# A change to a kernel

A Trainium2 kernel in raw Bass. Each change is traced through the code before it is run; then its result is given, and at the end why.

## The inputs

From the reference program:

~~~python
kernel_name = 'mk_xattn_ffn_d1_seqx_r8_363d4e'
~~~

The reference program's inputs, by name, type and shape:

~~~text
x: float32 [8, 128, 128]
ctx_1024: float32 [8, 128, 128]
L0_xattn_Wq: float32 [128, 128]
L0_xattn_bq: float32 [128]
L0_xattn_Wk: float32 [128, 128]
L0_xattn_bk: float32 [128]
L0_xattn_Wv: float32 [128, 128]
L0_xattn_bv: float32 [128]
L0_xattn_Wo: float32 [128, 128]
L0_xattn_bo: float32 [128]
L0_ffn_wq: float32 [128, 128]
L0_ffn_wk: float32 [128, 128]
L0_ffn_wv: float32 [128, 128]
L0_ffn_wo: float32 [128, 128]
L0_ffn_w1: float32 [128, 512]
L0_ffn_w2: float32 [512, 128]
L0_ffn_w3: float32 [128, 512]
L0_ffn_attn_norm_w: float32 [128]
L0_ffn_ff_norm_w: float32 [128]
L0_ffn_moe_norm_w: float32 [128]
L0_ffn_router_w: float32 [128, 8]
L0_ffn_ew1: float32 [8, 128, 128]
L0_ffn_ew2: float32 [8, 128, 128]
L0_ffn_ew3: float32 [8, 128, 128]
~~~

## The kernel

This version passes the check below. Parts that the changes do not touch are left out, as marked.

~~~python
from contextlib import ExitStack
import concourse.bass as bass
from concourse import mybir
F32 = mybir.dt.float32
F32R = mybir.dt.float32r
BF16 = mybir.dt.bfloat16
ALU = mybir.AluOpType
ACT = mybir.ActivationFunctionType
AX_X = mybir.AxisListType.X
P = 128
D = 128
H = 16
DK = D // H
FF = 512
NE = 8
EH = 128
EPS = 1e-5
SCALE = 1.0 / float(DK) ** 0.5
MASKED = -1e30
TERMS = 3
# ... lines 21 to 29 stand in the diff
ROWS = ("bv", "bo", "attn_w", "ff_w", "moe_w")
def build(nc, x, ctxT, proj_a, proj_b, row_vectors, gate, up_, down, out):
    B = x.shape[0]
    NI = 2 * B
    NP = B // 2
    NC = B // 4
    NJ = FF // P + NE
    ND = FF // P
    with ExitStack() as ctx:
# ... lines 39 to 44 left out
        x_sb = sb("x_sb", [P, B, D])
        xn = sb("xn", [P, B, D])
        x2 = sb("x2", [P, B, D])
        xn2 = sb("xn2", [P, B, D])
        hh = xn
        xh = sb("xh", [P, B, D])
# ... lines 51 to 54 left out
        hT = ctxT_sb[:, 0:4 * P].rearrange("p (a n) -> p a n", a=2)
# ... lines 56 to 59 left out
        q_parts = sb("q_parts", [P, 2, TERMS, 2 * P], BF16)
        k_parts = sb("k_parts", [P, 2, 2 * TERMS - 1, 2 * P], BF16)
        q_stack = sb("q_stack", [P, NP, H, 2 * P], BF16)
        k_stack = sb("k_stack", [P, NP, H, 2 * P], BF16)
        v_aug = sb("v_aug", [P, B, H, DK + 1])
# ... lines 65 to 83 left out
        ones_row = sb("ones_row", [2, 2 * P], BF16)
        ident = sb("ident", [P, P])
        ident_bf = sb("ident_bf", [P, P], BF16)
        causal_bf = sb("causal_bf", [P, P], BF16)
# ... lines 88 to 95 left out
        rows = {name: rows_sb[:, n, :] for n, name in enumerate(ROWS)}
        gate_w = sb("gate_w", [P, NJ * P])
        up_w = sb("up_w", [P, NJ * P])
# ... lines 99 to 102 left out
        down_w = sb("down_w", [P, NJ, D])
        logits = sb("logits", [P, B, NE])
        rt = sb("rt", [P, 6, 4, NE])
        rmx = sb("rmx", [P, 2, 4])
        cmp = sb("cmp", [P, 2, 4, NE, NE])
        before = sb("before", [P, NE, NE])
# ... lines 109 to 113 left out
        late = q_stack[:, 0, :, :].rearrange("p h n -> p (h n)").bitcast(F32)
# ... lines 115 to 119 left out
        o_ps = pb("o_ps", [P, 4 * P])
        oT_ps = pb("oT_ps", [P, 4 * P])
        m_ps = pb("m_ps", [P, 4 * P])
        f_ps = pb("f_ps", [P, 4 * P])
# ... lines 124 to 126 left out
        scratch = nc.dram_tensor("parts_dram", (2 * NP, 1 + TERMS, P, TERMS * 2 * P), BF16, kind="Internal").ap()
# ... lines 128 to 131 left out
        ld_rows = sem("ld_rows")
        ld_up = sem("ld_up")
        ld_down = sem("ld_down")
        consts = sem("consts")
        c_zero = sem("c_zero")
        row_set = sem("row_set")
        k_ones = sem("k_ones")
        ones_set = sem("ones_set")
# ... lines 140 to 143 left out
        ln1_ready = sem("ln1_ready")
        xbo_ready = sem("xbo_ready")
# ... lines 146 to 155 left out
        q_split = sem("q_split")
        k_split = sem("k_split")
        k_wrap = sem("k_wrap")
        q_out = sem("q_out")
        k_out = sem("k_out")
        stack = [sem(f"stack{f}") for f in range(2 * NP)]
        v_ps = sem("v_ps")
        v_ready = sem("v_ready")
# ... lines 164 to 169 left out
        maxrow_ready = sem("maxrow_ready")
        maxrow_in = [sem("maxrow_in0"), sem("maxrow_in1")]
        sk_ready = sem("sk_ready")
# ... lines 173 to 180 left out
        onT_sb = sem("onT_sb")
        wo_ready = sem("wo_ready")
        wo_read = sem("wo_read")
        st2 = sem("st2")
        ss_a = sem("ss_a")
        rr_a = sem("rr_a")
        awn_done = sem("awn_done")
        h_ready = sem("h_ready")
        hT_psr = sem("hT_psr")
        hT_sb = sem("hT_sb")
        hsplit = sem("hsplit")
        xh_ready = sem("xh_ready")
        wsplit = sem("wsplit")
        rt_shift = sem("rt_shift")
        rt_exp = sem("rt_exp")
# ... lines 196 to 211 left out
        stored = sem("stored")
# ... lines 213 to 216 left out
        def in_stack(b):
            return b // 2, slice(P * (b % 2), P * (b % 2 + 1))
        def front_of(slot):
            if slot in (1, 3):
                return 2 + slot // 2
            p, odd = divmod(slot - 2 - LAG_POST, 2)
            return NP + p if not odd and 0 <= p < NP else None
        def hfront_of(slot):
            p, odd = divmod(slot - B - GAP - 2 - LAG_POST, 2)
            return p if not odd and 0 <= p < NP else None
        def router_of(slot):
            for c in range(NC):
# ... lines 229 to 252 stand in the diff
        @block.sync
        def _(sp):
            x_v = x.rearrange("b s d -> s b d")
            sp.dma_start(x_sb[:, 0:2, :], x_v[:, 0:2, :]).then_inc(ld_x[0], 16)
# ... lines 257 to 306 stand in the diff
                    b = 4 * c + 2 * t
                    sp.dma_start(out.rearrange("b s d -> s b d")[:, b:b + 2, :], y_out[:, b:b + 2, :])\
                        .then_inc(stored, 16)
            sp.wait_ge(stored, 16 * 2 * NC)
        @block.gpsimd
        def _(pool):
            chain = [0]
            def link(ins):
                chain[0] += 1
                ins.then_inc(pool_chain, 1)
                pool.wait_ge(pool_chain, chain[0])
# ... lines 318 to 320 left out
            pool.affine_select(out=ident[:, :], in_=ident[:, :], compare_op=ALU.not_equal, fill=1.0, base=0,
                               pattern=[[-1, P]], channel_multiplier=1).then_inc(consts, 1)
# ... lines 323 to 327 left out
            def split_k(f):
                pool.wait_ge(k_sb, f + 1)
                if f >= 2:
                    pool.wait_ge(k_out, 16 * (f - 1))
                s, r, t = qk[:, f % 2, 1], resid[:, 1], k_parts[:, f % 2]
                link(pool.tensor_tensor(r, s, t[:, 0], ALU.subtract))
                pool.tensor_scalar(t[:, 1], r, 1.0, 0.0, ALU.mult, ALU.add).then_inc(k_split, 1)
                pool.wait_ge(k_split, 2 * f + 1)
                pool.tensor_tensor(t[:, 2], r, t[:, 1], ALU.subtract).then_inc(k_split, 1)
            def split_x(f):
                pool.wait_ge(xnT_sb, f + 1)
                c, src = pair_cols(f - NP), inT[:, f % 2, :]
                link(pool.tensor_scalar(xn2T_hi[:, c], src, 1.0, 0.0, ALU.mult, ALU.add))
                pool.tensor_tensor(xn2T_lo[:, c], src, xn2T_hi[:, c].bitcast(F32), ALU.subtract)\
                    .then_inc(xsplit, 1)
            def split_h(p):
                pool.wait_ge(hT_sb, p + 1)
                c = pair_cols(p)
                link(pool.tensor_scalar(hT_hi[:, c], hT[:, p % 2], 1.0, 0.0, ALU.mult, ALU.add))
                pool.tensor_tensor(hT_lo[:, c], hT[:, p % 2], hT_hi[:, c].bitcast(F32), ALU.subtract)\
# ... lines 348 to 353 stand in the diff
                        .then_inc(wsplit, 1)
            def rstd2(b):
                pool.wait_ge(ln2_stats, b + 1)
                pool.tensor_tensor(rstd[:, 1, b:b + 1], ve[:, 1, b:b + 1], half_neg[:, b:b + 1], ALU.pow)\
                    .then_inc(ln2_rstd, 1)
            def rms(kind, t):
                link(pool.tensor_scalar(ms[:, kind, t], ss[:, kind, t], 1.0 / D, EPS, ALU.mult, ALU.add))
                return pool.tensor_tensor(rr[:, kind, t], ms[:, kind, t], half_neg[:, t], ALU.pow)
            def mask(i, q):
                pool.wait_ge(exp_done, NQ * i + q + 1)
# ... lines 364 to 420 stand in the diff
                for t in range(4):
                    pool.wait_ge(y1_mul, 4 * c + t + 1)
                    pool.tensor_tensor(y1[:, t, :], y1[:, t, :], xh[:, 4 * c + t, :], ALU.add)\
                        .then_inc(y1_ready, 1)
                for t in range(0, 4, 2):
                    pool.wait_ge(ss_m, 4 * c + t + 2)
                    rms(2, slice(4 * c + t, 4 * c + t + 2)).then_inc(rr_m, 1)
        @block.scalar
        def _(act):
            act.dma_start(pa[:, :], proj_a).then_inc(ld_pa, 16)
            act.dma_start(rows_sb[:, :, :].rearrange("p r d -> p (r d)"),
                          bass.AP(tensor=row_vectors.tensor, offset=row_vectors.offset,
                                  ap=[[0, P], [1, len(ROWS) * D]])).then_inc(ld_rows, 16)
            act.dma_start(pb_[:, :], proj_b).then_inc(ld_pb, 16)
            def evac_xnT(f):
                act.wait_ge(xnT_ps, f + 1)
                if f >= 2:
                    act.wait_ge(v_ps, f - 1)
                if f >= NP + 2:
                    act.wait_ge(xsplit, f - NP - 1)
                act.copy(inT[:, f % 2, :], f_ps[:, 0:2 * P]).then_inc(xnT_sb, 1)
# ... lines 442 to 447 left out
            def evac_k(f):
                act.wait_ge(k_ps if f < 2 else q_ps, f + 1)
                if f >= 2:
                    act.wait_ge(k_split, 2 * (f - 1))
                    act.wait_ge(k_wrap, f - 1)
                    act.wait_ge(k_out, 16 * (f - 1))
                evac_part(f, 1, front_k_ps(f), bk_sb, k_parts[:, f % 2, 0]).then_inc(k_sb, 1)
            def evac_q(f):
                act.wait_ge(q_ps, f + 1)
                if f >= 2:
                    act.wait_ge(q_split, f - 1)
                    act.wait_ge(q_out, 16 * (f - 1))
                evac_part(f, 0, f_ps[:, 0:2 * P], bq_sb, q_parts[:, f % 2, 0]).then_inc(q_sb, 1)
            def exps(i, q):
                act.wait_ge(sk_ready, NQ * i + q + 1)
                if i >= 2:
                    act.wait_ge(pv_done, NQ * (i - 1))
                act.activation(probs[:, i % 2, QH * P * q:QH * P * (q + 1)], s_kq[:, bank(q)], ACT.Exp,
                               scale=SCALE).then_inc(exp_done, 1)
            def take_maxrow(i):
                act.wait_ge(maxT_ready, i + 1)
                if i >= 2:
                    act.wait_ge(maxrow_in[i % 2], 16 * (i // 2))
                act.copy(maxrow[:, i % 2, :], m_ps[0:2 * H, 0:P]).then_inc(maxrow_ready, 1)
            def evac_o(i):
                act.wait_ge(pv_done, NQ * (i + 1))
                if i >= 2:
                    act.wait_ge(oT_ready, 2 * (i - 1))
                act.copy(o_sb[:, i % 2, :], o_ps[:, :]).then_inc(o_out, 1)
            def evac_onT(i):
                act.wait_ge(onT_ready, i + 1)
                if i >= 2:
                    act.wait_ge(wo_ready, i - 1)
                act.copy(o_normT[:, i % 2, :], m_ps[:, 0:P]).then_inc(onT_sb, 1)
            def attn_out(i):
# ... lines 483 to 485 left out
                    act.wait_ge(awn_done, b - 1)
                act.copy(aw[:, i % 2, :], m_ps[:, 0:P]).then_inc(wo_read, 1)
                act.wait_ge(wo_read, i + 1)
# ... lines 489 to 500 stand in the diff
                    act.wait_ge(g_ready, J - 1)
                act.activation(sil[:, J % 2, :], hu_ps[J % 2][:, 0:4 * P], ACT.Silu).then_inc(silu_done, 1)
            def square(kind, src, done, c, t):
                if 4 * c + t:
                    act.wait_ge(done, 4 * c + t)
                act.activation(junk[:, :], src[:, t, :], ACT.Square,
                               accum_out=ss[:, kind, 4 * c + t:4 * c + t + 1]).then_inc(done, 1)
            def moe_squares(c):
                act.wait_ge(ss_f, 4 * (c + 1))
                for t in range(4):
                    act.wait_ge(acc_step, 4 * (NE * (c + 1) - 1) + t + 1)
                    square(2, moe, ss_m, c, t)
            def ff_block(J):
                c, j = divmod(J, NJ)
# ... lines 515 to 517 left out
                if j == ND + 1:
                    act.wait_ge(dense_ready, c + 1)
                    if c:
                        act.wait_ge(y1_mul, 4 * c)
                    act.copy(f_sb[:, :, :].rearrange("p t d -> p (t d)"), d_ps[:, :]).then_inc(dense_sb, 1)
                    act.wait_ge(dense_sb, c + 1)
# ... lines 524 to 567 stand in the diff
        @block.tensor
        def _(pe):
            def need(sems, count):
                for s in sems:
                    pe.wait_ge(s, count)
            def front_in(f):
                if f == 1:
                    pe.wait_ge(q_sb, 1)
                if f >= 2:
                    pe.wait_ge(v_ready, f)
                src = xn if f < NP else xn2
                pe.wait_ge(ln1_ready if f < NP else ln2_ready, 2 * (f % NP) + 2)
# ... lines 580 to 582 left out
            def front_k(f):
# ... lines 584 to 591 left out
                w, src = (wts["wkT"], ctxT_sb[:, pair_cols(f)]) if f < NP else (wts["fwk"], inT[:, f % 2, :])
                pe.matmul(front_k_ps(f), w[:, :], src, start=True, stop=True).then_inc(k_ps, 1)
            def front_q(f):
                pe.wait_ge(xnT_sb, f + 1)
                w = wts["wqT"] if f < NP else wts["fwq"]
                pe.matmul(f_ps[:, 0:2 * P], w[:, :], inT[:, f % 2, :], start=True, stop=True).then_inc(q_ps, 1)
            def front_v(f):
# ... lines 599 to 605 left out
                for t in range(2):
                    src = ctxT_sb[:, cols(2 * f + t)] if f < NP else inT[:, f % 2, cols(t)]
# ... lines 608 to 613 left out
            def scores_for_max(i, q):
                u = NQ * i + q
                if q == 0 and i % 2 == 0:
                    pe.wait_ge(stack[i // 2], 16 * 2 * TERMS)
# ... lines 618 to 622 left out
                if causal:
                    pe.matmul(o, ident_bf[:, :],
                              causal_bf[:, :].rearrange("p (a k) -> p a k", a=1).broadcast_to([P, QH, P]),
                              start=True, stop=False, skip_group_check=True)
                for n in range(QH):
                    h = QH * q + n
# ... lines 629 to 642 stand in the diff
                u = NQ * i + q
                if u == 0:
                    pe.wait_ge(k_ones, 16)
# ... lines 646 to 651 left out
                for n in range(QH):
                    h = QH * q + n
                    mm = pe.matmul(o[:, cols(n)], k_stack[0:SROWS + 2, p, h, c], q_stack[0:SROWS + 2, p, h, c],
                                   start=True, stop=True)
                mm.then_inc(sk_ready, 1)
            def probs_v(i, q):
                b, u = i % B, NQ * i + q
                if u == 0:
                    pe.wait_ge(ones_set, 2)
                if q == 0:
                    pe.wait_ge(v_ready, i // 2 + 1)
                if q == 0 and i >= 1:
                    pe.wait_ge(o_out, i)
                if i >= B:
                    pe.wait_ge(masked, u - NQ * B + 1)
                else:
                    pe.wait_ge(exp_done, u + 1)
                for n in range(QH):
                    h = QH * q + n
                    mm = pe.matmul(o_ps[32 * n:32 * n + DK + 1, cols(q)], v_aug[:, b, h, :],
                                   probs[:, i % 2, cols(h)], start=True, stop=True)
                mm.then_inc(pv_done, 1)
            def o_transpose(i, half):
                pe.wait_ge(o_out, i + 1)
                if i == 0:
                    pe.wait_ge(k_sb, 2)
                if i >= 1:
                    pe.wait_ge(on_ready, i)
# ... lines 680 to 694 stand in the diff
                pe.wait_ge(v_ready, 2 * NP)
                if p >= 1:
                    pe.wait_ge(hT_sb, p)
                pe.wait_ge(h_ready, 2 * p + 2)
                for t in range(2):
                    mm = pe.transpose(f_ps[:, cols(t)], hh[:, 2 * p + t, :], ident[:, :])
                mm.then_inc(hT_psr, 1)
            pe.wait_ge(consts, 1)
            front_in(0)
            front_k(0)
            front_q(0)
# ... lines 706 to 710 left out
            pe.wait_ge(consts, 3)
# ... lines 712 to 741 left out
            def down_expert(c, e):
                k = NE * c + e
                pe.wait_ge(g_ready, NJ * c + ND + e + 1)
                if k < 2:
                    pe.wait_ge((on_ready, wo_read)[k], NI)
                else:
                    pe.wait_ge(acc_step, 4 * (k - 1))
                for t in range(4):
                    mm = pe.matmul(e_ps[k % 2][:, cols(t)], g_exp[:, k % 2, cols(t)], down_w[:, ND + e, :],
                                   start=True, stop=True)
                mm.then_inc(down_ready, 1)
            def ff_block(J):
                c, j = divmod(J, NJ)
                up(J)
                if c and j == 0:
                    down_expert(c - 1, NE - 1)
                if j == ND:
                    down_dense(c)
# ... lines 760 to 795 stand in the diff
        @block.vector
        def _(dve):
            chain = [0]
            def link(ins):
                chain[0] += 1
                ins.then_inc(dve_chain, 1)
                dve.wait_ge(dve_chain, chain[0])
            def ln1_stats(p):
                dve.wait_ge(ld_x[min(p, 1)], 16)
                for b in (2 * p, 2 * p + 1):
                    link(dve.bn_stats(stats[:, 0, b, :], x_sb[:, b, :]))
                    dve.bn_aggr(mv[:, 0, b, :], stats[:, 0, b, :]).then_inc(ln_stats, 1)
            def ln1_apply(p):
                dve.wait_ge(ln_rstd, p + 1)
                for b in (2 * p, 2 * p + 1):
                    dve.tensor_scalar(xn[:, b, :], x_sb[:, b, :], mv[:, 0, b, 0:1], rstd[:, 0, b:b + 1],
                                      ALU.subtract, ALU.mult).then_inc(ln1_ready, 1)
            def split_q(f, step):
# ... lines 814 to 827 left out
            def wrap_k(f):
                dve.wait_ge(k_split, 2 * f + 1)
                if f >= 2:
                    dve.wait_ge(k_out, 16 * (f - 1))
                dve.tensor_copy(k_parts[:, f % 2, TERMS:], k_parts[:, f % 2, 0:TERMS - 1]).then_inc(k_wrap, 1)
            def take_v(f):
                dve.wait_ge(v_ps, f + 1)
                b = 2 * (f % NP)
                src = front_v_ps(f)[:, 0:2 * P].rearrange("p (b h d) -> p b h d", b=2, h=H)
                dst = v_aug[:, b:b + 2, :, 0:DK]
                if f < NP:
                    if f == 0:
                        dve.wait_ge(ld_rows, 16)
                    for t in range(2):
                        ins = dve.tensor_tensor(dst[:, t], src[:, t],
# ... lines 843 to 848 left out
            def maxima(i, q):
                dve.wait_ge(sq_ready, NQ * i + q + 1)
                dve.tensor_reduce(negmax[:, i % 2, QH * q:QH * (q + 1)],
                                  s_qk[:, bank(q)].rearrange("p (h k) -> p h k", h=QH), AX_X, ALU.max,
                                  negate=True).then_inc(max_done, 1)
            def split_max(i, part):
# ... lines 855 to 863 left out
            def reciprocal(i):
# ... lines 865 to 867 left out
            def normalise(i):
# ... lines 869 to 875 left out
            def residual(b):
                dve.wait_ge(wo_ready, b + 1)
                dve.wait_ge(xbo_ready, b + 1)
                dve.tensor_tensor(x2[:, b, :], m_ps[:, 0:P], x_sb[:, b, :], ALU.add).then_inc(wo_read, 1)
            def ln2_stats_step(b, step):
                if step == 0:
                    dve.wait_ge(wo_read, b + 1)
                    dve.bn_stats(stats[:, 1, b, :], x2[:, b, :]).then_inc(st2, 1)
                if step == 1:
                    dve.wait_ge(st2, 2 * b + 1)
                    dve.bn_aggr(mv[:, 1, b, :], stats[:, 1, b, :]).then_inc(st2, 1)
                if step == 2:
                    dve.wait_ge(st2, 2 * b + 2)
                    dve.tensor_scalar(ve[:, 1, b:b + 1], mv[:, 1, b, 1:2], EPS, None, ALU.add)\
                        .then_inc(ln2_stats, 1)
            def ln2_apply(b):
# ... lines 892 to 898 stand in the diff
                    .then_inc(awn_done, 1)
                dve.wait_ge(awn_done, b + 1)
                dve.tensor_tensor(hh[:, b, :], awn[:, b % 2, :], xn2[:, b, :], ALU.add).then_inc(h_ready, 1)
            def route_shift(c):
                lg = logits[:, 4 * c:4 * c + 4, :]
                dve.wait_ge(v_ready, NP + 2 * c + 2)
                if c:
                    dve.wait_ge(rt_shift, c)
                link(dve.tensor_reduce(rmx[:, 0, :], lg, AX_X, ALU.max))
                dve.tensor_tensor(rt[:, 2 + c], lg, wide(rmx[:, 0, :]), ALU.subtract).then_inc(rt_shift, 1)
            def wide(v):
                return v.rearrange("p (t a) -> p t a", a=1).broadcast_to([P, 4, NE])
            def route_gates(c):
                dve.wait_ge(rt_exp, c + 1)
                if c:
                    dve.wait_ge(gates_ready, c)
                dve.wait_ge(consts, 4)
# ... lines 916 to 930 left out
            def gated(J):
                c, j = divmod(J, NJ)
                dve.wait_ge(silu_done, J + 1)
                if j < ND:
# ... lines 935 to 938 left out
                    dst = g_dense[:, j, :]
                else:
# ... lines 941 to 945 left out
                    dst = g_exp[:, k % 2, :]
                dve.tensor_tensor(dst, sil[:, J % 2, :], hu_ps[J % 2][:, 4 * P:8 * P], ALU.mult)\
                    .then_inc(g_ready, 1)
            def add_expert(c, e):
# ... lines 950 to 955 left out
                for t in range(4):
                    g = gates[:, 4 * c + t, e:e + 1]
                    src = e_ps[k % 2][:, cols(t)]
# ... lines 959 to 977 left out
            def ff_block(J):
# ... lines 979 to 986 left out
                if j == ND + 4:
                    if c == 0:
                        dve.wait_ge(xh_ready, B)
                    dve.wait_ge(rr_f, c + 1)
                    if c:
                        dve.wait_ge(y_ready, 4 * c)
                    for t in range(4):
                        dve.scalar_tensor_tensor(out=y1[:, t, :], in0=f_sb[:, t, :],
# ... lines 995 to 1013 stand in the diff
            ln1_stats(3)
# ... lines 1015 to 1061 stand in the diff
            finish(NC - 1)
def kernel(**inputs):
    import numpy as _np
    import concourse.bacc as _bacc
# ... lines 1066 to 1069 left out
    xa = {n: a["L0_xattn_" + n] for n in ("Wq", "bq", "Wk", "bk", "Wv", "bv", "Wo", "bo")}
# ... lines 1071 to 1087 left out
    args = [nc.dram_tensor(name, v.shape, _mybir.dt.from_np(v.dtype), kind="ExternalInput").ap()
# ... lines 1089 to 1093 left out
~~~

## The check

Each version is built for the chip and then run in the instruction-level simulator with its race detector on. The run must end, and the outputs must be finite and agree with the reference within bounds. A version can fail by a data race, a semaphore race, a deadlock, NaN or inf, wrong values, a read of memory that it has not written, or a refusal by the build. The simulator fills memory that was never written with NaN and refuses most reads of bytes that still belong to an earlier tile.

## Change 1, to the kernel above

~~~diff
--- before.py
+++ after.py
@@ -21,9 +21,7 @@
 SROWS = TERMS * TERMS * DK
 QH = 4
 NQ = H // QH
-FRONT_IN, FRONT_QK, FRONT_V = 2, 3, 0
-LAG_EXP, LAG_POST = 2, 4
-LAG_PV = 4 * LAG_EXP + 2
+LAG_POST = 4
 GAP = 1
 PROJ_A = ("wqT", "wkT", "bq", "bk")
 PROJ_B = ("wvT", "woT", "fwq", "fwk", "fwv", "fwo", "router")
@@ -229,24 +227,33 @@
                 if slot == 2 + LAG_POST + 4 * c + 3:
                     return c
             return None
-        SLOTS = NI + GAP + LAG_POST + 1
+        SLOTS = NI + GAP + LAG_POST + 2
         def item_at(slot):
             if 0 <= slot < B:
                 return slot
             return slot - GAP if B + GAP <= slot < NI + GAP else None
-        def quarter_at(unit):
-            i = item_at(unit // NQ)
-            return None if i is None else (i, unit % NQ)
+        def cross_at(slot, odd=None):
+            i = item_at(slot)
+            return i if i is not None and i < B and odd in (None, i % 2) else None
+        def self_at(slot):
+            i = item_at(slot)
+            return i if i is not None and i >= B else None
+        def self_front_of(slot):
+            f = front_of(slot)
+            return f if f is not None and f >= NP else None
+        def at(stage, which, *args):
+            if which is not None:
+                stage(which, *args)
+        def early(table, slot, place):
+            return table.get((slot - NI - GAP, place))
+        PE_EARLY = {(1, 1): 0, (2, 0): 1, (2, 2): 2, (3, 0): 3, (3, 2): 4, (4, 0): 5, (4, 2): 6}
+        ACT_EARLY = {(1, 1): 0, (2, 0): 1, (2, 1): 2, (3, 0): 3, (3, 1): 4, (4, 0): 5, (4, 1): 6}
+        DVE_EARLY = {(2, 0): 0, (2, 1): 1, (3, 0): 2, (3, 1): 3, (4, 0): 4, (4, 1): 5}
+        WEIGHTS = {(2, 0): 0, (2, 1): 1, (2, 2): 2, (4, 0): 3, (4, 1): 4, (4, 2): 5, (5, 0): 6, (5, 1): 7, (5, 2): 8, (7, 0): 9, (7, 1): 10, (7, 2): 11}
         def front_k_ps(f):
             return oT_ps[:, 0:2 * P] if f < 2 else f_ps[:, 2 * P:4 * P]
         def front_v_ps(f):
             return m_ps if f < 2 else f_ps
-        S = NI + GAP
-        PE_EARLY = {(S + 1, 1): 0, (S + 2, 0): 1, (S + 2, 2): 2, (S + 3, 0): 3, (S + 3, 2): 4, (S + 4, 0): 5,
-                    (S + 4, 2): 6}
-        ACT_EARLY = {(S + 1, 3): 0, (S + 2, 1): 1, (S + 2, 3): 2, (S + 3, 1): 3, (S + 3, 3): 4, (S + 4, 1): 5,
-                     (S + 4, 3): 6}
-        DVE_EARLY = {(S + 2, 1): 0, (S + 2, 2): 1, (S + 3, 1): 2, (S + 3, 2): 3, (S + 4, 1): 4, (S + 4, 2): 5}
         def bank(q):
             return slice(4 * P * (q % 2), 4 * P * (q % 2 + 1))
         block = ctx.enter_context(nc.Block())
@@ -257,50 +264,64 @@
             sp.dma_start(ctxT_sb[:, 0:4 * P], ctxT[:, 0:4 * P]).then_inc(ld_ctx[0], 16)
             sp.dma_start(x_sb[:, 2:B, :], x_v[:, 2:B, :]).then_inc(ld_x[1], 16)
             sp.dma_start(ctxT_sb[:, 4 * P:], ctxT[:, 4 * P:]).then_inc(ld_ctx[1], 16)
-            def store_parts(f):
-                q, k = q_parts[:, f % 2], k_parts[:, f % 2]
+            def store_q(f):
+                sp.wait_ge(q_split, f + 1)
+                sp.dma_start(scratch[f, 0], q_parts[:, f % 2].rearrange("p t n -> p (t n)")).then_inc(q_out, 16)
+            def store_k(f):
+                k = k_parts[:, f % 2]
                 rotations = bass.AP(tensor=k.tensor, offset=k.offset,
                                     ap=[list(k.ap[0]), [2 * P, TERMS], [1, TERMS * 2 * P]])
-                sp.wait_ge(q_split, f + 1)
-                sp.dma_start(scratch[f, 0], q.rearrange("p t n -> p (t n)")).then_inc(q_out, 16)
                 sp.wait_ge(k_split, 2 * (f + 1))
                 sp.wait_ge(k_wrap, f + 1)
                 sp.dma_start(scratch[f, 1:].rearrange("s p m -> p s m"), rotations).then_inc(k_out, 16)
-            def load_stack(f):
-                p = f % NP
+            def load_rows(f, s, dst, src):
+                r = slice(s * TERMS * DK, (s + 1) * TERMS * DK)
+                sp.dma_start(dst[r, f % NP, :, :], src.rearrange("(h d) (t n) -> (d t) h n", h=H, t=TERMS))\
+                    .then_inc(stack[f], 16)
+            def load_q(f):
                 if f >= NP:
                     sp.wait_ge(sk_ready, NQ * (2 * (f - NP) + 2))
-                for stored, dst, src in ((q_out, q_stack, [0] * TERMS), (k_out, k_stack, range(1, 1 + TERMS))):
-                    sp.wait_ge(stored, 16 * (f + 1))
-                    for s in range(TERMS):
-                        r = slice(s * TERMS * DK, (s + 1) * TERMS * DK)
-                        sp.dma_start(dst[r, p, :, :],
-                                     scratch[f, src[s]].rearrange("(h d) (t n) -> (d t) h n", h=H, t=TERMS))\
-                            .then_inc(stack[f], 16)
+                sp.wait_ge(q_out, 16 * (f + 1))
+                for s in range(TERMS):
+                    load_rows(f, s, q_stack, scratch[f, 0])
+            def load_k(f):
+                if f >= NP:
+                    sp.wait_ge(sk_ready, NQ * (2 * (f - NP) + 2))
+                sp.wait_ge(k_out, 16 * (f + 1))
+                for s in range(TERMS):
+                    load_rows(f, s, k_stack, scratch[f, 1 + s])
+            def load_weights(n):
+                dst, src, done = ((gate_w[:, :], gate, ld_up), (up_w[:, :], up_, ld_up),
+                                  (down_w[:, :, :].rearrange("p j d -> p (j d)"), down, ld_down))[n]
+                sp.dma_start(dst, src).then_inc(done, 16)
+            def set_ones(_):
+                sp.wait_ge(row_set, 1)
+                sp.dma_start(k_stack[SROWS:SROWS + 2, :, :, :].rearrange("r p h n -> r (p h) n"),
+                             ones_row[:, :].rearrange("r (a n) -> r a n", a=1).broadcast_to([2, NP * H, 2 * P]))\
+                    .then_inc(k_ones, 16)
             def maxrows(i):
                 sp.wait_ge(maxrow_ready, i + 1)
                 p, c = in_stack(i % B)
                 sp.dma_start(q_stack[SROWS:SROWS + 2, p, :, c], maxrow[:, i % 2, :])\
                     .then_inc(maxrow_in[i % 2], 16)
-            store_parts(0)
-            load_stack(0)
-            sp.wait_ge(row_set, 1)
-            sp.dma_start(k_stack[SROWS:SROWS + 2, :, :, :].rearrange("r p h n -> r (p h) n"),
-                         ones_row[:, :].rearrange("r (a n) -> r a n", a=1).broadcast_to([2, NP * H, 2 * P]))\
-                .then_inc(k_ones, 16)
-            store_parts(1)
-            load_stack(1)
+            store_q(0)
+            store_k(0)
+            load_q(0)
+            load_k(0)
+            set_ones(0)
+            store_q(1)
+            store_k(1)
+            load_q(1)
+            load_k(1)
             for n in range(SLOTS):
-                if item_at(n - 1) is not None:
-                    maxrows(item_at(n - 1))
-                if n == 1:
-                    sp.dma_start(gate_w[:, :], gate).then_inc(ld_up, 16)
-                    sp.dma_start(up_w[:, :], up_).then_inc(ld_up, 16)
-                if n == 3:
-                    sp.dma_start(down_w[:, :, :].rearrange("p j d -> p (j d)"), down).then_inc(ld_down, 16)
-                if front_of(n - 1) is not None:
-                    store_parts(front_of(n - 1))
-                    load_stack(front_of(n - 1))
+                at(maxrows, item_at(n - 1))
+                at(load_weights, {1: 0}.get(n))
+                at(load_weights, {1: 1}.get(n))
+                at(load_weights, {3: 2}.get(n))
+                at(store_q, front_of(n - 1))
+                at(store_k, front_of(n - 1))
+                at(load_q, front_of(n - 1))
+                at(load_k, front_of(n - 1))
             for c in range(NC):
                 for t in range(2):
                     sp.wait_ge(y_ready, 4 * c + 2 * t + 2)
@@ -348,6 +369,8 @@
                     .then_inc(hsplit, 1)
             def split_weights(j):
                 c = cols(j)
+                if j == 0:
+                    pool.wait_ge(ld_up, 32)
                 for w, hi, lo in ((gate_w, gate_hi, gate_lo), (up_w, up_hi, up_lo)):
                     link(pool.tensor_scalar(hi[:, c], w[:, c], 1.0, 0.0, ALU.mult, ALU.add))
                     pool.tensor_tensor(lo[:, c], w[:, c], hi[:, c].bitcast(F32), ALU.subtract)\
@@ -364,57 +387,54 @@
                 v = probs[:, i % 2, QH * P * q:QH * P * (q + 1)].rearrange("p (h q) -> p h q", h=QH)
                 pool.affine_select(out=v, in_=v, compare_op=ALU.is_ge, fill=0.0, base=0,
                                    pattern=[[0, QH], [1, P]], channel_multiplier=-1).then_inc(masked, 1)
+            def more_constants(_):
+                link(pool.memset(ident_bf[:, :], 0.0))
+                pool.affine_select(out=ident_bf[:, :], in_=ident_bf[:, :], compare_op=ALU.not_equal, fill=1.0,
+                                   base=0, pattern=[[-1, P]], channel_multiplier=1).then_inc(consts, 1)
+                link(pool.memset(causal_bf[:, :], 0.0))
+                pool.affine_select(out=causal_bf[:, :], in_=causal_bf[:, :], compare_op=ALU.is_ge, fill=MASKED,
+                                   base=0, pattern=[[-1, P]], channel_multiplier=1).then_inc(consts, 1)
+                link(pool.memset(before[:, :, :], 1.0))
+                pool.affine_select(out=before[:, :, :], in_=before[:, :, :], compare_op=ALU.is_gt, fill=0.0,
+                                   base=0, pattern=[[1, NE], [-1, NE]], channel_multiplier=0).then_inc(consts, 1)
+            def add_bo(p):
+                if p == 0:
+                    pool.wait_ge(ld_rows, 16)
+                pool.wait_ge(ln1_ready, 2 * p + 2)
+                for b in (2 * p, 2 * p + 1):
+                    pool.tensor_tensor(x_sb[:, b, :], x_sb[:, b, :], rows["bo"][:, :], ALU.add)\
+                        .then_inc(xbo_ready, 1)
+            def rstd_a(i):
+                pool.wait_ge(ss_a, i - B + 1)
+                rms(0, slice(i - B, i - B + 1)).then_inc(rr_a, 1)
+            def add_x2(i):
+                pool.wait_ge(h_ready, i - B + 1)
+                pool.tensor_tensor(xh[:, i - B, :], x2[:, i - B, :], hh[:, i - B, :], ALU.add).then_inc(xh_ready, 1)
             rstd1(0)
             split_k(0)
             rstd1(1)
             split_k(1)
-            link(pool.memset(ident_bf[:, :], 0.0))
-            pool.affine_select(out=ident_bf[:, :], in_=ident_bf[:, :], compare_op=ALU.not_equal, fill=1.0,
-                               base=0, pattern=[[-1, P]], channel_multiplier=1).then_inc(consts, 1)
-            link(pool.memset(causal_bf[:, :], 0.0))
-            pool.affine_select(out=causal_bf[:, :], in_=causal_bf[:, :], compare_op=ALU.is_ge, fill=MASKED,
-                               base=0, pattern=[[-1, P]], channel_multiplier=1).then_inc(consts, 1)
-            link(pool.memset(before[:, :, :], 1.0))
-            pool.affine_select(out=before[:, :, :], in_=before[:, :, :], compare_op=ALU.is_gt, fill=0.0,
-                               base=0, pattern=[[1, NE], [-1, NE]], channel_multiplier=0).then_inc(consts, 1)
+            more_constants(0)
             rstd1(2)
             rstd1(3)
-            pool.wait_ge(ld_rows, 16)
-            for p in range(NP):
-                pool.wait_ge(ln1_ready, 2 * p + 2)
-                for b in (2 * p, 2 * p + 1):
-                    pool.tensor_tensor(x_sb[:, b, :], x_sb[:, b, :], rows["bo"][:, :], ALU.add)\
-                        .then_inc(xbo_ready, 1)
-            weights_left = list(range(NJ))
+            add_bo(0)
+            add_bo(1)
+            add_bo(2)
+            add_bo(3)
             for n in range(SLOTS):
-                f, i, j = front_of(n), item_at(n - LAG_EXP), item_at(n - LAG_POST)
-                late = item_at(n - LAG_POST - 1)
-                own_mask = i is not None and i >= B
-                if own_mask:
-                    for q in range(NQ):
-                        mask(i, q)
-                if f is not None:
-                    split_k(f)
-                if j is not None and j < B:
-                    rstd2(j)
-                if j is not None and j >= B:
-                    pool.wait_ge(ss_a, j - B + 1)
-                    rms(0, slice(j - B, j - B + 1)).then_inc(rr_a, 1)
-                if f is not None and f >= NP:
-                    split_x(f)
-                if n == 2:
-                    pool.wait_ge(ld_up, 32)
-                if n >= 2 and f is None:
-                    for _ in range(3):
-                        if weights_left:
-                            split_weights(weights_left.pop(0))
-                if late is not None and late >= B:
-                    b = late - B
-                    pool.wait_ge(h_ready, b + 1)
-                    pool.tensor_tensor(xh[:, b, :], x2[:, b, :], hh[:, b, :], ALU.add).then_inc(xh_ready, 1)
-                p = hfront_of(n)
-                if p is not None:
-                    split_h(p)
+                at(mask, self_at(n - 2), 0)
+                at(mask, self_at(n - 2), 1)
+                at(mask, self_at(n - 2), 2)
+                at(split_k, front_of(n))
+                at(mask, self_at(n - 2), 3)
+                at(rstd2, cross_at(n - 4))
+                at(rstd_a, self_at(n - 4))
+                at(split_x, self_front_of(n))
+                at(split_weights, WEIGHTS.get((n, 0)))
+                at(split_weights, WEIGHTS.get((n, 1)))
+                at(split_weights, WEIGHTS.get((n, 2)))
+                at(add_x2, self_at(n - 5))
+                at(split_h, hfront_of(n))
             for c in range(NC):
                 pool.wait_ge(ss_f, 4 * (c + 1))
                 rms(1, slice(4 * c, 4 * c + 4)).then_inc(rr_f, 1)
@@ -489,12 +509,15 @@
                 act.activation(junk[:, :], aw[:, i % 2, :], ACT.Square, accum_out=ss[:, 0, b:b + 1])\
                     .then_inc(ss_a, 1)
                 act.wait_ge(ss_a, b + 1)
-            evac_xnT(0)
-            evac_k(0)
-            evac_q(0)
-            evac_k(1)
-            evac_xnT(1)
-            evac_q(1)
+            def evac_hT(p):
+                act.wait_ge(hT_psr, p + 1)
+                if p >= 2:
+                    act.wait_ge(hsplit, p - 1)
+                act.copy(hT[:, p % 2, :], f_ps[:, 0:2 * P]).then_inc(hT_sb, 1)
+            def route_exp(c):
+                act.wait_ge(rt_shift, c + 1)
+                act.activation(rt[:, 4 + c].rearrange("p t e -> p (t e)"),
+                               rt[:, 2 + c].rearrange("p t e -> p (t e)"), ACT.Exp).then_inc(rt_exp, 1)
             def silu(J):
                 act.wait_ge(up_ready, J + 1)
                 if J >= 2:
@@ -524,44 +547,28 @@
                     act.wait_ge(*((ss_m, 4 * c) if c else (ss_a, B)))
                     for t in range(4):
                         square(1, f_sb, ss_f, c, t)
+            evac_xnT(0)
+            evac_k(0)
+            evac_q(0)
+            evac_k(1)
+            evac_xnT(1)
+            evac_q(1)
             for n in range(SLOTS):
-                f, i, j = front_of(n), item_at(n - LAG_EXP), item_at(n - LAG_POST)
-                pv, p = item_at(n - LAG_EXP - 1), hfront_of(n)
-                if i is not None:
-                    exps(i, 0)
-                if pv is not None:
-                    evac_o(pv)
-                if item_at(n - 1) is not None:
-                    take_maxrow(item_at(n - 1))
-                if i is not None:
-                    exps(i, 1)
-                if (n, 1) in ACT_EARLY:
-                    ff_block(ACT_EARLY[n, 1])
-                if j is not None:
-                    evac_onT(j)
-                if i is not None:
-                    exps(i, 2)
-                if f is not None:
-                    evac_xnT(f)
-                if j is not None and j >= B:
-                    attn_out(j)
-                if i is not None:
-                    exps(i, 3)
-                if f is not None:
-                    evac_k(f)
-                    evac_q(f)
-                if p is not None:
-                    act.wait_ge(hT_psr, p + 1)
-                    if p >= 2:
-                        act.wait_ge(hsplit, p - 1)
-                    act.copy(hT[:, p % 2, :], f_ps[:, 0:2 * P]).then_inc(hT_sb, 1)
-                c = router_of(n)
-                if c is not None:
-                    act.wait_ge(rt_shift, c + 1)
-                    act.activation(rt[:, 4 + c].rearrange("p t e -> p (t e)"),
-                                   rt[:, 2 + c].rearrange("p t e -> p (t e)"), ACT.Exp).then_inc(rt_exp, 1)
-                if (n, 3) in ACT_EARLY:
-                    ff_block(ACT_EARLY[n, 3])
+                at(exps, item_at(n - 2), 0)
+                at(take_maxrow, item_at(n - 1))
+                at(evac_xnT, front_of(n))
+                at(evac_o, item_at(n - 3))
+                at(exps, item_at(n - 2), 1)
+                at(ff_block, early(ACT_EARLY, n, 0))
+                at(evac_onT, item_at(n - 4))
+                at(evac_k, front_of(n))
+                at(evac_q, front_of(n))
+                at(exps, item_at(n - 2), 2)
+                at(attn_out, self_at(n - 4))
+                at(exps, item_at(n - 2), 3)
+                at(evac_hT, hfront_of(n))
+                at(route_exp, router_of(n))
+                at(ff_block, early(ACT_EARLY, n, 1))
             for J in range(len(ACT_EARLY), NC * NJ):
                 ff_block(J)
             moe_squares(NC - 1)
@@ -629,14 +636,11 @@
                     mm = pe.matmul(o[:, n], q_stack[0:SROWS, p, h, c], k_stack[0:SROWS, p, h, c],
                                    start=not causal, stop=True, skip_group_check=causal)
                 mm.then_inc(sq_ready, 1)
-            def max_transpose(n, i):
+            m_read = [(v_ready, 2)]
+            def max_transpose(i):
                 pe.wait_ge(neg_split, i + 1)
-                if i == 0:
-                    pe.wait_ge(v_ready, 2)
-                if i >= 1:
-                    pe.wait_ge(maxrow_ready, i)
-                if item_at(n - 1 - LAG_POST) is not None:
-                    pe.wait_ge(wo_read, item_at(n - 1 - LAG_POST) + 1)
+                pe.wait_ge(*m_read.pop())
+                m_read.append((maxrow_ready, i + 1))
                 pe.matmul(m_ps[0:2 * H, 0:P], neg_parts[:, i % 2].rearrange("p t h -> p (t h)"), ident_bf[:, :],
                           start=True, stop=True).then_inc(maxT_ready, 1)
             def scores_for_exp(i, q):
@@ -680,15 +684,17 @@
                 for g in (2 * half, 2 * half + 1):
                     mm = pe.transpose(oT_ps[:, cols(g)], o_sb[:, i % 2, cols(g)], ident[:, :])
                 mm.then_inc(oT_ready, 1)
-            def on_transpose(n, i):
+            def on_transpose(i):
                 pe.wait_ge(on_ready, i + 1)
-                if item_at(n - 1) is not None:
-                    pe.wait_ge(maxrow_ready, item_at(n - 1) + 1)
-                if i >= 1:
-                    pe.wait_ge(wo_read, i)
+                pe.wait_ge(*m_read.pop())
+                m_read.append((onT_sb, i + 1))
                 pe.transpose(m_ps[:, 0:P], o_norm[:, i % 2, :], ident[:, :]).then_inc(onT_ready, 1)
             def project_o(i):
                 pe.wait_ge(onT_sb, i + 1)
+                if m_read[-1][0] is not onT_sb:
+                    pe.wait_ge(*m_read[-1])
+                m_read.pop()
+                m_read.append((wo_read, i + 1))
                 pe.matmul(m_ps[:, 0:P], o_normT[:, i % 2, :], (wts["woT"] if i < B else wts["fwo"])[:, :],
                           start=True, stop=True).then_inc(wo_ready, 1)
             def h_transpose(p):
@@ -760,36 +766,31 @@
                 if j > ND:
                     down_expert(c, j - ND - 1)
             for n in range(SLOTS):
-                f, j, ot = front_of(n), item_at(n - LAG_POST), item_at(n - LAG_EXP - 1)
-                for q in range(NQ):
-                    sq, sk, pv = (quarter_at(NQ * n + q - lag) for lag in (0, NQ * LAG_EXP, LAG_PV))
-                    if pv is not None and pv[1] == NQ - 1:
-                        probs_v(*pv)
-                    if sq is not None:
-                        scores_for_max(*sq)
-                    if q == 1 and item_at(n - 1) is not None:
-                        max_transpose(n, item_at(n - 1))
-                    if q == 2 and j is not None:
-                        on_transpose(n, j)
-                    if q == 3 and j is not None:
-                        project_o(j)
-                    if sk is not None:
-                        scores_for_exp(*sk)
-                    if pv is not None and pv[1] != NQ - 1:
-                        probs_v(*pv)
-                    if q == FRONT_V and front_of(n - 1) is not None:
-                        front_v(front_of(n - 1))
-                    if q == FRONT_IN and f is not None:
-                        front_in(f)
-                    if q == FRONT_QK and f is not None:
-                        front_k(f)
-                        front_q(f)
-                    if q >= 2 and ot is not None:
-                        o_transpose(ot, q - 2)
-                    if q == 2 and hfront_of(n) is not None:
-                        h_transpose(hfront_of(n))
-                    if (n, q) in PE_EARLY:
-                        ff_block(PE_EARLY[n, q])
+                at(scores_for_max, item_at(n), 0)
+                at(scores_for_exp, item_at(n - 2), 0)
+                at(probs_v, item_at(n - 3), 2)
+                at(max_transpose, item_at(n - 1))
+                at(front_in, front_of(n))
+                at(ff_block, early(PE_EARLY, n, 0))
+                at(probs_v, item_at(n - 3), 3)
+                at(scores_for_max, item_at(n), 1)
+                at(scores_for_exp, item_at(n - 2), 1)
+                at(front_k, front_of(n))
+                at(front_q, front_of(n))
+                at(on_transpose, item_at(n - 4))
+                at(ff_block, early(PE_EARLY, n, 1))
+                at(scores_for_max, item_at(n), 2)
+                at(scores_for_exp, item_at(n - 2), 2)
+                at(probs_v, item_at(n - 2), 0)
+                at(o_transpose, item_at(n - 3), 0)
+                at(project_o, item_at(n - 4))
+                at(h_transpose, hfront_of(n))
+                at(ff_block, early(PE_EARLY, n, 2))
+                at(scores_for_max, item_at(n), 3)
+                at(scores_for_exp, item_at(n - 2), 3)
+                at(probs_v, item_at(n - 2), 1)
+                at(o_transpose, item_at(n - 3), 1)
+                at(front_v, front_of(n))
             for J in range(len(PE_EARLY), NC * NJ):
                 ff_block(J)
             down_expert(NC - 1, NE - 1)
@@ -892,7 +893,8 @@
                 dve.wait_ge(ln2_rstd, b + 1)
                 dve.tensor_scalar(xn2[:, b, :], x2[:, b, :], mv[:, 1, b, 0:1], rstd[:, 1, b:b + 1],
                                   ALU.subtract, ALU.mult).then_inc(ln2_ready, 1)
-            def attn_norm(b):
+            def attn_norm(i):
+                b = i - B
                 dve.wait_ge(rr_a, b + 1)
                 dve.scalar_tensor_tensor(out=awn[:, b % 2, :], in0=aw[:, b % 2, :], scalar=rr[:, 0, b:b + 1],
                                          in1=rows["attn_w"][:, :], op0=ALU.mult, op1=ALU.mult)\
@@ -995,19 +997,27 @@
                                                  scalar=rr[:, 1, 4 * c + t:4 * c + t + 1],
                                                  in1=rows["ff_w"][:, :], op0=ALU.mult, op1=ALU.mult)\
                             .then_inc(y1_mul, 1)
+            def set_ones_row(_):
+                dve.memset(ones_row[:, :], 1.0).then_inc(row_set, 1)
+            def set_ones_columns(_):
+                dve.memset(v_aug[:, :, :, DK:DK + 1], 1.0).then_inc(ones_set, 1)
+            def clear_o(_):
+                dve.memset(o_ps[:, :], 0.0).then_inc(ones_set, 1)
             ln1_stats(0)
-            dve.memset(ones_row[:, :], 1.0).then_inc(row_set, 1)
+            set_ones_row(0)
             ln1_apply(0)
-            dve.memset(v_aug[:, :, :, DK:DK + 1], 1.0).then_inc(ones_set, 1)
+            set_ones_columns(0)
             ln1_stats(1)
-            for step in range(3):
-                split_q(0, step)
+            split_q(0, 0)
+            split_q(0, 1)
+            split_q(0, 2)
             wrap_k(0)
             ln1_apply(1)
             take_v(0)
-            dve.memset(o_ps[:, :], 0.0).then_inc(ones_set, 1)
-            for step in range(3):
-                split_q(1, step)
+            clear_o(0)
+            split_q(1, 0)
+            split_q(1, 1)
+            split_q(1, 2)
             wrap_k(1)
             take_v(1)
             ln1_stats(2)
@@ -1015,47 +1025,30 @@
             ln1_apply(2)
             ln1_apply(3)
             for n in range(SLOTS):
-                i, f, j, last = item_at(n), front_of(n), item_at(n - LAG_POST), item_at(n - LAG_POST - 1)
-                coming = item_at(n + 1 - LAG_POST)
-                front = front_of(n - 1)
-                if i is not None:
-                    maxima(i, 0)
-                if front is not None:
-                    split_q(front, 1)
-                if last is not None and last < B and last % 2 == 0:
-                    ln2_apply(last)
-                if last is not None and last >= B:
-                    attn_norm(last - B)
-                if front is not None:
-                    split_q(front, 2)
-                for q in (1, 2):
-                    if i is not None:
-                        maxima(i, q)
-                    if (n, q) in DVE_EARLY:
-                        ff_block(DVE_EARLY[n, q])
-                    if q == 1 and front is not None:
-                        take_v(front)
-                cross = j is not None and j < B
-                if i is not None:
-                    maxima(i, 3)
-                if cross:
-                    residual(j)
-                for step in range(3):
-                    if cross:
-                        ln2_stats_step(j, step)
-                    if i is not None and step < 2:
-                        split_max(i, step)
-                    if coming is not None and step:
-                        (reciprocal, normalise)[step - 1](coming)
-                if f is not None:
-                    wrap_k(f)
-                    split_q(f, 0)
-                if cross and j % 2:
-                    ln2_apply(j)
-                if router_of(n) is not None:
-                    route_shift(router_of(n))
-                if 0 <= n - NI - GAP < NC:
-                    route_gates(n - NI - GAP)
+                at(maxima, item_at(n), 0)
+                at(split_q, front_of(n - 1), 1)
+                at(ln2_apply, cross_at(n - 5, 0))
+                at(attn_norm, self_at(n - 5))
+                at(split_q, front_of(n - 1), 2)
+                at(maxima, item_at(n), 1)
+                at(ff_block, early(DVE_EARLY, n, 0))
+                at(take_v, front_of(n - 1))
+                at(maxima, item_at(n), 2)
+                at(ff_block, early(DVE_EARLY, n, 1))
+                at(residual, cross_at(n - 4))
+                at(maxima, item_at(n), 3)
+                at(ln2_stats_step, cross_at(n - 4), 0)
+                at(split_max, item_at(n), 0)
+                at(ln2_stats_step, cross_at(n - 4), 1)
+                at(split_max, item_at(n), 1)
+                at(reciprocal, item_at(n - 3))
+                at(ln2_stats_step, cross_at(n - 4), 2)
+                at(normalise, item_at(n - 3))
+                at(wrap_k, front_of(n))
+                at(split_q, front_of(n), 0)
+                at(ln2_apply, cross_at(n - 4, 1))
+                at(route_shift, router_of(n))
+                at(route_gates, {NI + GAP: 0, NI + GAP + 1: 1}.get(n))
             for J in range(len(DVE_EARLY), NC * NJ):
                 ff_block(J)
             add_expert(NC - 1, NE - 1)
~~~

### Trace

**Step 1, inventory, in diff order.**
- Constants: FRONT_*, LAG_EXP and LAG_PV go; LAG_POST = 4 stays.
- Helpers: SLOTS gains one; `cross_at`, `self_at`, `self_front_of`, `at`, `early` and `WEIGHTS` appear; `quarter_at` and `S` go; the EARLY tables are rekeyed.
- SP: stores and loads are split into q and k functions (q_out, k_out, stack, sk_ready).
- Pool: the `ld_up` wait moves into `split_weights`; mask 3 moves behind `split_k`; constants, `add_bo`, `rstd_a` and `add_x2` become functions.
- ACT: `take_maxrow` and `evac_xnT` precede `evac_o`; `evac_k/q` precede exps 2.
- PE: m_ps waits become `m_read`; `max_transpose`, `front_in`, `front_k/q`, `front_v` and `project_o` move earlier.
- DVE: `attn_norm` takes i; `residual` precedes maxima 3; the setup is unrolled.

**Step 2, indices.** The literal calls `add_bo(0..3)` and `ln1_stats(3)` fit B=8, so NP=4, NC=2, NI=16, NJ=12, SLOTS=23. Items 0..7 sit at slots 0..7 and 8..15 at 9..16. Fronts 2 and 3 are at slots 1 and 3, fronts 4..7 at 6, 8, 10, 12; h-fronts at 15, 17, 19, 21. Slot 22: `item_at(17)` is None, `front_of(22)` has p=8, `hfront_of(22)` is odd, no table key has offset 5. The new slot is empty. `at` tests `is not None`, so index 0 still runs. `front_of(-1)` is odd and `front_of(0)` has p=-3; both give None.

**Step 3, tables.** Old `(S+1,1)` was slot 18; `early` looks up 18-17=1 at place 1. ACT place 1 is the old quarter 3, place 0 the old quarter 1. DVE places 0 and 1 are the old 1 and 2. The old weights ran three per slot at n≥2 without a front: slots 2, 4, 5, 7, which is `WEIGHTS` exactly. The wait on `ld_up` 32 runs at j=0, the first trip, so all later ones are covered.

**Step 4, SP.** `store_q` and `store_k` keep q_split, k_split and k_wrap ahead of their DMAs. `load_k` repeats a wait already met. Each stack[f] gets 3+3 increments of 16 = 96, matching `16 * 2 * TERMS`. k_out and q_out still count one DMA per front, and `maxrows` first in the slot is as before.

**Step 5, m_ps by `m_read`.** Does any writer overtake a reader? Slot 1: `max_transpose(0)` waits v_ready 2 and pushes (maxrow_ready,1). Slot 2 waits maxrow_ready 1. Slot 4: max(3) waits maxrow_ready 3 and pushes 4; `on_transpose(0)` waits that and pushes onT_sb 1; `project_o(0)` waits onT_sb 1, sees the same object, and pushes (wo_read,1). Slot 5: max(4) waits wo_read 1. Slot 9 has no max: on(5) waits wo_read 5 from slot 8. Slot 12 has no on: max(10) waits wo_read 8; slot 13's max waits maxrow_ready 11. Slots 18 to 20 run on/project only, ending with wo_read 16, which `down_expert` also awaits for k=1. wo_read is incremented once per item, by `residual` or `attn_out`. Every change of writer has its reader finished, so the bank stays free of collisions.

**Step 6, f_ps.** `front_in(2)` now comes in the first quarter of slot 1. Could `evac_q(1)` still be reading? It waits v_ready 2; `take_v(1)` follows `split_q(1, …)` on DVE, which consumes the output of `evac_q(1)`. Covered as far as the split's left-out wait shows. For f=4 at slot 6, v_ready 4 comes from `take_v(3)` at slot 4. `front_q` waits xnT_sb; `evac_k` waits q_ps for f≥2, so it does not read during those writes. `front_k`'s waits are left out; the old PE path between `front_in` and `front_k` held no other wait on `evac_xnT` either, so the move removes no ordering.

**Step 7, `front_v` now ends slot n.** It writes f_ps while `evac_q(f)` may read it. Its waits at lines 599 to 605 are left out. In the old order, what stood between was `scores_for_max(·,0)`, `scores_for_exp(·,0)` and `probs_v(·,2)`; the last awaits exps 2, which came before `evac_q` on ACT. So that order came from a wait in `front_v`, which is untouched. If it also awaits xsplit, Pool reaches `split_x(f)` after `rstd2(n-4)`, which needs DVE ln2 step 2, behind `reciprocal(n-3)`, fed by `o_transpose(n-3,1)`. That transpose stands before `front_v` on PE. No cycle.

**Step 8, front input supply.** `front_in(4)` at slot 6 needs ln2_ready 2: `ln2_apply(0)` is in DVE slot 5 and `ln2_apply(1)` at its end. Those need `rstd2(0)` and `rstd2(1)`, Pool slots 4 and 5. `front_in(7)` at slot 12 needs 8: item 7 ends in DVE slot 11. Nothing in DVE slot n-1 waits on PE slot n.

**Step 9, ACT against PE within a slot.** `evac_xnT(f)` needs `front_in(f)`, placed before `probs_v(n-3,3)`; `evac_o` then needs that quarter. PE's first demand for o_out n-2 is `probs_v(n-2,0)` in the third group. `take_maxrow` needs `max_transpose(n-1)`, which needs neg_split from DVE slot n-1. `evac_onT` needs `on_transpose`, which needs maxrow_ready, produced earlier on ACT. `evac_k/q` need `front_k/q`, already issued ahead of `on_transpose`. `attn_out` between exps 2 and 3 needs `project_o`, ahead of `scores_for_exp(·,3)`. All edges point forward.

**Step 10, Pool and DVE.** `split_k(f)` after mask 2 needs k_sb, produced before exps 2; `wrap_k` on DVE comes at the slot's end. PE's `probs_v(n-2,0)` and `(…,1)` need masks 0 and 1, ahead of it. `residual(n-4)` before maxima 3 needs `project_o(n-4)`, issued before `scores_for_max(n,3)`; that needs max_done for quarter 1, done already. `probs_v(n-3,3)` needs mask 3 from the previous Pool slot.

**Step 11, tail.** `h_transpose(0)` at slot 15 needs h_ready 2; `attn_norm(9)` is in DVE slot 15 before maxima 1, with `rstd_a(9)` in Pool slot 14. It receives i and uses `b = i - B`, as `rstd_a` and `add_x2` do. PE J=5 at slot 21 needs g_ready 5, from DVE J=4 at slot 21 place 0, with silu 4 at the end of ACT slot 20. J=6 needs g_ready 6 from place 1. On ACT, `evac_hT(3)` follows J=5 and precedes J=6; PE has `h_transpose(3)` in the same order. `route_shift` at slots 9 and 13 needs v_ready 6 and 8, from `take_v` in the same DVE slots earlier.

**Step 12, weighing.** No new operand or dtype appears, and no wait is lost without a stronger one in its place. The riskiest access is `front_in`/`front_v` on f_ps and `max_transpose` on m_ps; the latter is closed by `pe.wait_ge(*m_read.pop())`, the former by `pe.wait_ge(v_ready, f)` and by left-out waits that the old order already needed. The forecast is a pass, with residual doubt on those left-out lines.

Verdict before the run: it passes the check (chance of passing: 87 in 100).

### Result

The version passed the check.

## Why change 1 passed

A near version deadlocked:

~~~text
DeadlockException: Deadlock detected!
simulate(): machine quiescent with 29 timeline(s) still parked — deadlock:
  core 0 I-1081: parked on SemWait { wait: SyncWait { sync_type: semaphore, id: 179, ant_name: Some("up_ready"), wait_mode: sem_ge_imm, wait_value: Some(8), wait_reg: None }, receive_overhead_ns: 4 }
  core 0 I-206: parked on SemWait { wait: SyncWait { sync_type: semaphore, id: 193, ant_name: Some("y_ready"), wait_mode: sem_ge_imm, wait_value: Some(2), wait_reg: None }, receive_overhead_ns: 0 }
[cut]
~~~

From that version to this one:

~~~diff
--- before.py
+++ after.py
@@ -255,10 +255,4 @@
         def front_v_ps(f):
             return m_ps if f < 2 else f_ps
-        S = NI + GAP
-        PE_EARLY = {(S + 1, 1): 0, (S + 2, 0): 1, (S + 2, 2): 2, (S + 3, 0): 3, (S + 3, 2): 4, (S + 4, 0): 5,
-                    (S + 4, 2): 6}
-        ACT_EARLY = {(S + 1, 3): 0, (S + 2, 1): 1, (S + 2, 3): 2, (S + 3, 1): 3, (S + 3, 3): 4, (S + 4, 1): 5,
-                     (S + 4, 3): 6}
-        DVE_EARLY = {(S + 2, 1): 0, (S + 2, 2): 1, (S + 3, 1): 2, (S + 3, 2): 3, (S + 4, 1): 4, (S + 4, 2): 5}
         def bank(q):
             return slice(4 * P * (q % 2), 4 * P * (q % 2 + 1))
~~~

The fragile place is the change of key convention. `early` now looks up `table.get((slot - NI - GAP, place))`, so keys must be offsets from slot 17, such as `(1, 1)`. The new tables map PE J=0 to 6, ACT 0 to 6 and DVE 0 to 5 onto slots 18 to 21, and the loops after the slots resume at `len(PE_EARLY)`, `len(ACT_EARLY)` and `len(DVE_EARLY)`.

The near version kept the old definitions below the new ones. They overwrite the names with absolute keys from `(S + 1, 1)`, slot 18. Offsets seen by `early` never exceed 22 - 17 = 5, so every lookup gives None and `at` silently skips the block. PE and ACT then begin at J=7, DVE at J=6. ACT's `act.wait_ge(up_ready, J + 1)` asks for 8: the message's `up_ready` with `wait_value: Some(8)`. PE has skipped seven blocks; it then stalls at the latest on `g_ready` 7 in `down_expert`, or earlier in `up`, whose body is not printed, since DVE needs `silu_done` 7. SP's `y_ready` 2 is downstream.

The deciding rule comes from the code: every block before `len(table)` must be found by a lookup. Deleting the old definitions keeps it. For m_ps, the `m_read` hand-over awaits the last reader before each `max_transpose`, `on_transpose` and `project_o`.

On a chip. No chip run of this version is shown, and a pass in the simulator leaves that open.

The trace in hindsight. The forecast was right. Step 3 decided it: `early` "looks up 18-17=1 at place 1", and slot 21 gives 4, so all entries are reached; step 11 followed J=5 and J=6 through PE, ACT and DVE. The trace did not say that an unmatched key skips a block while `range(len(PE_EARLY), NC * NJ)` still counts it, which is the near version's hang. Steps 6 and 7, and the `max_done` claim in step 10, rested on left-out lines; the pass settles in the simulator that the moved `front_in`, `front_k` and `front_v` neither race nor deadlock.

To carry over. When table keys change from absolute slots to offsets, check that no later definition rebinds the table and that every entry is hit by some lookup, above all where a following loop starts at the table's length.
